# A change to a kernel

A Trainium2 kernel in raw Bass. Each change is traced through the code before it is run; then its result is given, and at the end why.

## The inputs

From the reference program:

~~~python
kernel_name = 'mk_lm_tower_d1_tok_ids512_r4_0ba816'
~~~

The reference program's inputs, by name, type and shape:

~~~text
x: int32 [8, 1024]
L0_tok_w: float32 [50257, 128]
L0_attn_Wq: float32 [128, 128]
L0_attn_Wk: float32 [128, 128]
L0_attn_Wv: float32 [128, 128]
L0_attn_Wo: float32 [128, 128]
L0_ffn_gate_w: float32 [64, 128]
L0_ffn_w1: float32 [64, 128, 64]
L0_ffn_w3: float32 [64, 128, 64]
L0_ffn_w2: float32 [64, 64, 128]
L0_ffn_sw1: float32 [128, 128]
L0_ffn_sw3: float32 [128, 128]
L0_ffn_sw2: float32 [128, 128]
~~~

## The kernel

This version passes the check below. Parts that the changes do not touch are left out, as marked.

~~~python
from contextlib import ExitStack
import concourse.bass as bass
from concourse import mybir
F32, BF16, I32, U32 = mybir.dt.float32, mybir.dt.bfloat16, mybir.dt.int32, mybir.dt.uint32
ALU = mybir.AluOpType
ACT = mybir.ActivationFunctionType
AX = mybir.AxisListType
P = 128
HEADS, HD = 8, 16
PAIRS = HEADS // 2
W = 64
EPS = 1e-5
SCALE = HD ** -0.5
MASKED = 1e30
CAP, ROUTE_SCALE = 256, 2.5
DEPTH = 4
HEAD_ROUNDS, TAIL_ROUNDS = 3, 3
GATHER, NORM1, PROJ, SCORE, VALUE, ATTN, OUTP, NORM2, GATE, ROUTE, SCATTER = range(11)
def lm_tower(nc, x, tok_w, Wq, Wk, Wv, Wo, gate_w, w1, w3, w2, sw1, sw3, sw2, out):
    BATCH, SEQ = x.shape
    E, D, H = w1.shape
    TILES = BATCH * SEQ // P
    SEQ_TILES = SEQ // P
    LOOPS = TILES // DEPTH - HEAD_ROUNDS
    EPAIRS = E // 2
    GROUPS = TILES // DEPTH
    SLOTS = E * CAP
    ROW = D + 4
    VW = 2 * HD + 1
    ZCOLS = 8 * ROW
    NO_ROW = 2 * BATCH * SEQ
    assert D == P and SEQ_TILES % 8 == 0 and 2 * H == P and E == W
    out_rows = out.rearrange("b s d -> (b s) d")
    xslots = nc.dram_tensor("xslots", [SLOTS, ROW], F32, kind="Internal").ap()
    ytok = nc.dram_tensor("ytok", [2 * BATCH * SEQ, D], F32, kind="Internal").ap()
    ctx = ExitStack()
    with ctx:
        def sb(name, shape, dt=F32):
            return ctx.enter_context(nc.sbuf_tensor(name, shape, dt))
        def sem(name):
            return ctx.enter_context(nc.semaphore(name))
        ident = sb("ident", [P, P])
        identb = sb("identb", [P, P], BF16)
        before = sb("before", [P, P], BF16)
        base = sb("base", [P, E], BF16)
        count = sb("count", [P, E], BF16)
        onesb = sb("onesb", [P, P], BF16)
        masks = sb("masks", [P, 2, 4, W], BF16)
        qscale = sb("qscale", [P, 2])
        limit_at = sb("limit_at", [P, E, 2])
# ... lines 51 to 54 left out
        neghalf = sb("neghalf", [P, 2])
        epscol = sb("epscol", [P, 2])
        zeros = sb("zeros", [P, ZCOLS])
        raw = sb("raw", [P, 4, P])
        wo_perm = sb("wo_perm", [P, P])
# ... lines 60 to 80 left out
        KT = sb("KT", [P, 2, DEPTH, W])
        QT = sb("QT", [P, 2, 2, 2, W])
        V = sb("V", [P, DEPTH, 2, PAIRS * VW])
# ... lines 84 to 92 left out
        top = sb("top", [P, 8])
        topi = sb("topi", [P, 8], U32)
        limit = sb("limit", [P, 3])
        pick = sb("pick", [P, 2, 2, E], BF16)
        rank = sb("rank", [P, 2, E])
        seat, over = sb("seat", [P, 2]), sb("over", [P, 2])
        slot = sb("slot", [P, DEPTH, 2], I32)
        xs = sb("xs", [P, DEPTH, 4, ROW])
        other = sb("other", [P, DEPTH, 4])
        row_f = sb("row_f", [P, DEPTH, 4])
        row_i = sb("row_i", [P, DEPTH, 4], I32)
        w13 = sb("w13", [P, DEPTH, 2, 2, H])
        w2s = sb("w2s", [P, DEPTH, P])
        xsT = sb("xsT", [P, 2, 4 * P])
        silu = sb("silu", [P, 2, 4, H])
        hid = sb("hid", [P, 2, 2, 2, H])
        hidT = sb("hidT", [P, 2, 2 * P])
        ys = sb("ys", [P, DEPTH, 4 * P])
        silu_sh, hid_sh = sb("silu_sh", [P, 2 * P]), sb("hid_sh", [P, 2 * P])
        wait_holder = sb("wait_holder", [P, 1])
        ysel = sb("ysel", [P, DEPTH, DEPTH, 2 * P])
        ps = ctx.enter_context(nc.psum_tensor("ps", [P, 8, 512], F32))
        def S(pair):
            return ps[:, pair, 0:2 * P]
        def PT(half):
            return ps[:, 4 + half, :]
        p_v = ps[:, 4, 0:P]
        p_xT, p_turn, p_x2T = ps[:, 6, 0:P], ps[:, 6, P:3 * P], ps[:, 6, 3 * P:4 * P]
        p_q, p_k, p_log = ps[:, 6, 0:P], ps[:, 6, P:2 * P], ps[:, 6, 2 * P:2 * P + E]
        p_wo, p_rank = ps[:, 7, 0:P], ps[:, 7, P:P + E]
        p_o = ps[:, 7, 0:2 * PAIRS * VW]
        consts_ready = sem("consts_ready")
        pool_setup = sem("pool_setup")
        dve_setup = sem("dve_setup")
        weights_in = sem("weights_in")
        ids_in = sem("ids_in")
        shared_in = sem("shared_in")
        setup_T, ids_ready, ids_T, wo_ready, act_setup = (
            sem("setup_T"), sem("ids_ready"), sem("ids_T"), sem("wo_ready"), sem("act_setup"))
        zeroed, ytok_zeroed = sem("zeroed"), sem("ytok_zeroed")
        id_picked = sem("id_picked")
        gathered = [sem(f"gathered{r}") for r in range(DEPTH)]
# ... lines 135 to 167 left out
        N_IDENT, N_POOL_SETUP, N_DVE_SETUP, N_WEIGHTS, N_ZERO = 2, 16, 16, 5, SLOTS // (P * 8)
        def place(i, u, k):
            s = DEPTH * HEAD_ROUNDS + u - k
            return DEPTH * i + s, i + s // DEPTH, s % DEPTH
        def live(t):
            return not isinstance(t, int) or 0 <= t < TILES
        def past(t, lag):
            return not isinstance(t, int) or t >= lag
        def rounds(eng, step):
            for i in range(-HEAD_ROUNDS, 0):
                for u in range(DEPTH):
                    step(i, u)
            with eng.Fori(0, LOOPS) as i:
                for u in range(DEPTH):
                    step(i, u)
            for i in range(LOOPS, LOOPS + TAIL_ROUNDS):
                for u in range(DEPTH):
                    step(i, u)
        def tile_cols(t, n=P):
            return bass.ds(t * n, n)
        def pair_rounds(eng, step, depth):
            for u in range(DEPTH):
                step(0, u)
            with eng.Fori(1, EPAIRS // DEPTH) as i:
                for u in range(DEPTH):
                    step(i, u)
            for u in range(depth - 1):
                step(EPAIRS // DEPTH, u)
        def pair_place(i, u, k):
            return DEPTH * i + (u - k), i + (u - k) // DEPTH, (u - k) % DEPTH
        def pair_live(j):
            return not isinstance(j, int) or 0 <= j < EPAIRS
        block = ctx.enter_context(nc.Block())
        @block.sync
        def _(sp):
# ... lines 203 to 207 left out
            def load_weights(j, r):
                sp.dma_start(w13[:, r, :, 0, :], w1[bass.ds(j * 2, 2)].rearrange("e d h -> d e h")).then_inc(w_in[r], 16)
                sp.dma_start(w13[:, r, :, 1, :], w3[bass.ds(j * 2, 2)].rearrange("e d h -> d e h")).then_inc(w_in[r], 16)
                sp.dma_start(w2s[:, r, :], w2[bass.ds(j * 2, 2)].rearrange("e h d -> (e h) d")).then_inc(w_in[r], 16)
            def load_slots(j, r):
                sp.dma_start(xs[:, r, :, :].rearrange("p (e i) f -> p e (i f)", e=2),
                             xslots[bass.ds(j * (2 * CAP), 2 * CAP), :].rearrange("(e p i) f -> p e (i f)", e=2, i=2)
                             ).then_inc(xs_in[r], 16)
            def step(i, u):
                t, q, r = place(i, u, NORM1)
                if live(t):
                    sp.wait_ge(gathered[r], 16 * (q + 1))
                    sp.dma_start(hres[:, tile_cols(t)], hg[:, r, :]).then_inc(res_saved[r], 16)
                t, q, r = place(i, u, GATE)
                if live(t):
                    sp.wait_ge(mix_ready, t + 3)
                    sp.dma_start(x2T_all[:, tile_cols(t)], mixT[:, r % 2, 1, :]).then_inc(x2T_saved[r % 2], 16)
                n = DEPTH * (i + HEAD_ROUNDS) + u - 1
                if isinstance(i, int) and 0 <= n < N_ZERO // 2:
                    for h in (2 * n, 2 * n + 1):
                        sp.dma_start(xslots[h * 8 * P:(h + 1) * 8 * P, :].rearrange("(p a) d -> p (a d)", p=P),
                                     zeros[:, :]).then_inc(zeroed, 16)
                n = DEPTH * (i - LOOPS) + u
                if isinstance(i, int) and 0 <= n < 8:
                    for h in (2 * n, 2 * n + 1):
                        rows = NO_ROW // 16
                        sp.dma_start(ytok[h * rows:(h + 1) * rows, :].rearrange("(p a) d -> p (a d)", p=P),
                                     zeros[:, 0:rows * D // P]).then_inc(ytok_zeroed, 16)
                if isinstance(i, int) and n == 8:
                    sp.dma_start(shared13[:, 0, :], sw1).then_inc(shared_in, 16)
                    sp.dma_start(shared13[:, 1, :], sw3).then_inc(shared_in, 16)
                    sp.dma_start(shared2[:, :], sw2).then_inc(shared_in, 16)
                    for r in range(DEPTH):
                        load_weights(r, r)
            rounds(sp, step)
            for r in range(DEPTH):
                sp.wait_ge(scattered[r], 32 * (TILES // DEPTH))
            for r in range(DEPTH):
                load_slots(r, r)
            def refill(j, r):
                if not isinstance(j, int) or j + DEPTH < EPAIRS:
                    sp.wait_ge(xsT_done, j + 1)
                    sp.wait_ge(tags_read, j + 1)
                    load_slots(j + DEPTH, r)
                if not isinstance(j, int) or 2 <= j < EPAIRS - 2:
                    sp.wait_ge(y_done, j - 1)
                    load_weights(j + 2, (r + 2) % DEPTH)
            for r in range(DEPTH):
# ... lines 256 to 261 left out
            def load_y(g, r):
                sp.dma_start(ysel[:, r, :, :],
                             ytok[bass.ds(g * (2 * DEPTH * P), 2 * DEPTH * P), :].rearrange("(n p k) d -> p n (k d)", p=P, k=2)
                             ).then_inc(y_in[r], 16)
            def store(g):
                sp.wait_ge(complete, g + 1)
                sp.dma_start(out_rows[bass.ds(g * (DEPTH * P), DEPTH * P), :].rearrange("(n p) d -> p n d", p=P),
                             hres[:, tile_cols(g, DEPTH * P)].rearrange("p (n d) -> p n d", d=D)).then_inc(stored, 16)
            for r in range(DEPTH):
                sp.wait_ge(y_out[r], 64 * (EPAIRS // DEPTH))
            for r in range(DEPTH):
                load_y(r, r)
            with sp.Fori(0, GROUPS // DEPTH - 1) as i:
                for r in range(DEPTH):
                    store(DEPTH * i + r)
                    load_y(DEPTH * (i + 1) + r, r)
            for r in range(DEPTH):
                store(GROUPS - DEPTH + r)
            sp.wait_ge(stored, 16 * GROUPS)
            sp.wait_ge(zeroed, 16 * N_ZERO)
            sp.wait_ge(ytok_zeroed, 16 * 16)
        @block.gpsimd
        def _(pool):
            done = [0]
            def link(ins):
                done[0] += 1
                ins.then_inc(pool_setup, 1)
                pool.wait_ge(pool_setup, done[0])
            link(pool.memset(ident[:, :], 0.0))
            link(pool.affine_select(out=ident[:, :], in_=ident[:, :], compare_op=ALU.not_equal, fill=1.0, base=0,
                                    pattern=[[-1, P]], channel_multiplier=1))
            assert done[0] == N_IDENT
            pool.memset(zeros[:, :], 0.0).then_inc(consts_ready, 1)
            link(pool.memset(onesb[:, :], 1.0))
            link(pool.memset(masks[:, :, :, :], 0.0))
            for half in range(2):
                rows = slice(half * W, half * W + W)
                for n, c in ((0, 2), (1, 1), (1, 2)):
                    pool.affine_select(out=masks[rows, n, c, :], in_=masks[rows, n, c, :], compare_op=ALU.is_ge,
                                       fill=MASKED, base=-1, pattern=[[1, W]], channel_multiplier=-1)
                for n, c in ((0, 0), (0, 3), (1, 0), (1, 3)):
                    ins = pool.affine_select(out=masks[rows, n, c, :], in_=masks[rows, n, c, :], compare_op=ALU.is_ge,
                                             fill=MASKED, base=0, pattern=[[-1, W]], channel_multiplier=1)
                link(ins)
            pool.wait_ge(id_picked, DEPTH)
            for r in range(DEPTH):
                pool.indirect_dma_start(out=hg[:, r, :], out_offset=None, in_=tok_w[:, :],
                                        in_offset=bass.IndirectOffsetOnAxis(ap=row_id[:, r:r + 1], axis=0)
                                        ).then_inc(gathered[r], 16)
            link(pool.memset(masks[:, 0, 1, :], MASKED))
            link(pool.affine_select(out=before[:, :], in_=onesb[:, :], compare_op=ALU.is_ge, fill=0.0, base=-1,
                                    pattern=[[1, P]], channel_multiplier=-1))
            link(pool.iota(expert_noi[:, :], pattern=[[1, E]], base=0, channel_multiplier=0))
            link(pool.iota(tagsi[:, :], pattern=[[2 * P, TILES]], base=-NO_ROW, channel_multiplier=2))
            link(pool.memset(neghalf[:, :], -0.5))
            link(pool.memset(epscol[:, :], EPS))
            link(pool.memset(limit[:, :], 0.0))
            link(pool.memset(count[:, :], 0.0))
# ... lines 320 to 322 left out
            def step(i, u):
                t, q, r = place(i, u, GATHER)
                if live(t) and past(t, DEPTH):
                    pool.wait_ge(id_picked, t + 1)
                    pool.wait_ge(xn_ready, t - DEPTH + 1)
                    pool.wait_ge(res_saved[r], 16 * q)
                t, q, r = place(i, u, SCATTER)
                if live(t):
                    pool.wait_ge(slot_ready, t + 1)
                    if isinstance(t, int) and t == 0:
                        pool.wait_ge(zeroed, 16 * N_ZERO)
                a, _, ar = place(i, u, NORM1)
                b, _, _ = place(i, u, NORM2)
                if live(a) or live(b):
# ... lines 337 to 339 left out
                    if live(b):
                        pool.wait_ge(aggr2, b + 1)
                    pool.tensor_tensor(rs[:, ar % 2, 0, lo:hi], mv[:, ar % 2, lo:hi, 1], epscol[:, lo:hi],
                                       ALU.add).then_inc(var_ready, 1)
                    pool.wait_ge(var_ready, a + 1)
                    pool.tensor_tensor(rs[:, ar % 2, 1, lo:hi], rs[:, ar % 2, 0, lo:hi], neghalf[:, lo:hi],
                                       ALU.pow).then_inc(rstd, 1)
                t, q, r = place(i, u, SCATTER)
                if live(t):
                    pool.wait_ge(rank_done, t + 1)
                    pool.tensor_tensor(count[:, :], count[:, :], pick[:, r % 2, 0, :], ALU.add).then_inc(counted_first, 1)
                    pool.wait_ge(counted_first, t + 1)
                    pool.tensor_tensor(count[:, :], count[:, :], pick[:, r % 2, 1, :], ALU.add).then_inc(counted, 1)
                t, q, r = place(i, u, GATHER)
                if live(t) and past(t, DEPTH):
                    pool.indirect_dma_start(out=hg[:, r, :], out_offset=None, in_=tok_w[:, :],
                                            in_offset=bass.IndirectOffsetOnAxis(ap=row_id[:, r:r + 1], axis=0)
                                            ).then_inc(gathered[r], 16)
                t, q, r = place(i, u, SCATTER)
                if live(t):
                    for k in range(2):
                        pool.indirect_dma_start(out=xslots[:, :],
                                                out_offset=bass.IndirectOffsetOnAxis(ap=slot[:, r, k:k + 1], axis=0),
                                                in_=x2[:, r, :], in_offset=None, bounds_check=SLOTS - 1,
                                                oob_is_err=False).then_inc(scattered[r], 16)
            rounds(pool, step)
            pool.wait_ge(ytok_zeroed, 16 * 16)
            pool.engine_nop().then_inc(held, 1)
            with pool.Fori(0, EPAIRS // DEPTH) as i:
                for r in range(DEPTH):
                    j = DEPTH * i + r
                    pool.wait_ge(held, j + 1)
                    pool.wait_ge(row_ready, j + 1)
                    pool.wait_ge(y_ready, 2 * (j + 1))
                    pool.tensor_tensor(wait_holder[:, :], neghalf[:, 0:1], epscol[:, 0:1], ALU.add).then_inc(held, 1)
                    for n in range(4):
                        pool.indirect_dma_start(out=ytok[:, :],
                                                out_offset=bass.IndirectOffsetOnAxis(ap=row_i[:, r, n:n + 1], axis=0),
                                                in_=ys[:, r, n * P:(n + 1) * P], in_offset=None, bounds_check=NO_ROW - 1,
                                                oob_is_err=False).then_inc(y_out[r], 16)
        @block.tensor
        def _(pe):
            pe.wait_ge(pool_setup, N_IDENT)
            pe.wait_ge(ids_ready, 1)
            pe.transpose(ps[:, 3, 0:TILES], ids_f[:, :], ident[0:TILES, 0:TILES]).then_inc(ids_T, 1)
            pe.wait_ge(weights_in, 16 * N_WEIGHTS)
# ... lines 386 to 393 left out
            def score(i, u, half):
                t, q, r = place(i, u, SCORE)
                if not live(t):
                    return
                pe.wait_ge(qk_ready, t + 1)
                c = 4 * W
                if r == 0:
                    start = (t % SEQ_TILES == 0) if isinstance(t, int) else (i & 1)
                    c = 4 * W - start * (4 * W)
                pairs = (2 * half, 2 * half + 1)
                for pair in pairs:
                    pe.matmul(S(pair), identb[:, :], masks[:, :, :, :].rearrange("p n w k -> p (n w k)")[:, bass.ds(c, 4 * W)], start=True, stop=False)
                for blk in range(2):
                    last = r if blk else (r - 1) % DEPTH
                    for pair in pairs:
                        rows = slice(32 * pair, 32 * pair + 32)
                        keys = KT[rows, :, :, :].rearrange("p f t k -> p (f t) k")[:, r:DEPTH + last + 1:DEPTH + last - r, :]
                        mm = pe.matmul(S(pair)[:, blk * P:(blk + 1) * P],
                                       QT[rows, r % 2, blk, :, :].rearrange("p a q -> p (a q)"), keys,
                                       start=False, stop=(blk == 1))
                mm.then_inc(s_done[half], 1)
            def turn_probs(t, r, half):
                pe.wait_ge(p_ready[half], t + 1)
                if past(t, 1):
                    pe.wait_ge(pT_ready[half], t)
                for n in range(4):
                    mm = pe.transpose(PT(half)[:, n * P:(n + 1) * P], prob[:, r % 2, half, n * P:(n + 1) * P], ident[:, :])
                mm.then_inc(pT_done[half], 1)
# ... lines 422 to 484 left out
                    if live(h):
                        pe.wait_ge(rank_read, h + 1)
                    pe.wait_ge(v_ready, e + 1)
                    for half in range(2):
                        pe.wait_ge(pT_ready[half], e + 1)
                        for n in range(2):
                            for blk in range(2):
                                pair = 2 * half + n
                                o0 = (blk * PAIRS + pair) * VW
                                k0 = (2 * n + blk) * P
                                mm = pe.matmul(p_o[:, o0:o0 + VW], probT[:, half, k0:k0 + P],
                                               V[:, er, blk, pair * VW:(pair + 1) * VW], start=True, stop=True)
                    mm.then_inc(o_done, 1)
            rounds(pe, step)
            pe.wait_ge(attn_ready, TILES)
            pe.wait_ge(shared_in, 48)
            for b in range(2):
                pe.wait_ge(x2T_saved[b], 16 * (TILES // 2))
            def pair_step(i, u):
                j, q, r = pair_place(i, u, 0)
                if pair_live(j):
                    pe.wait_ge(xs_in[r], 16 * (q + 1))
                    if past(j, 2):
                        pe.wait_ge(xsT_ready, j - 1)
                    for s in range(4):
                        mm = pe.transpose(ps[:, r % 2, s * P:(s + 1) * P], xs[:, r, s, 0:D], ident[:, :])
                    mm.then_inc(xsT_done, 1)
                j, q, r = pair_place(i, u, 1)
                if pair_live(j):
                    pe.wait_ge(sh_hid_ready, j + 1)
                    for n in range(2):
                        mm = pe.matmul(ps[:, 7, n * P:(n + 1) * P], hid_sh[:, n * P:(n + 1) * P], shared2[:, :],
                                       start=True, stop=True)
                    mm.then_inc(sh_done, 1)
                    pe.wait_ge(w_in[r], 48 * (q + 1))
                    pe.wait_ge(xsT_ready, j + 1)
                    if past(j, 2):
                        pe.wait_ge(hid_ready, j - 1)
                    for s in range(4):
                        mm = pe.matmul(ps[:, 2 + r % 2, s * P:(s + 1) * P], xsT[:, r % 2, s * P:(s + 1) * P],
                                       w13[:, r, s // 2, :, :], start=True, stop=True)
                    mm.then_inc(up_done, 1)
                j, q, r = pair_place(i, u, 0)
                if pair_live(j):
                    if past(j, 1):
                        pe.wait_ge(sh_added, j)
                    for n in range(2):
                        mm = pe.matmul(ps[:, 7, n * 2 * P:(n + 1) * 2 * P], shared13[:, n, :], x2T_all[:, tile_cols(j, 2 * P)],
                                       start=True, stop=True)
                    mm.then_inc(sh_up_done, 1)
                j, q, r = pair_place(i, u, 2)
                if pair_live(j):
                    pe.wait_ge(hid_ready, j + 1)
                    if past(j, 1):
                        pe.wait_ge(hidT_ready, j)
                    for n in range(2):
                        mm = pe.transpose(ps[:, 4, n * P:(n + 1) * P],
                                          hid[:, r % 2, n, :, :].rearrange("p e h -> p (e h)"), ident[:, :])
                    mm.then_inc(hidT_done, 1)
                j, q, r = pair_place(i, u, 3)
                if pair_live(j):
                    pe.wait_ge(hidT_ready, j + 1)
                    if past(j, 1):
                        pe.wait_ge(y_ready, 2 * j)
                    for n in range(2):
                        for e in range(2):
                            rows = slice(e * H, (e + 1) * H)
                            c = (r % 2) * 2 * P + n * P
                            mm = pe.matmul(ps[:, 5 + e, c:c + P], hidT[rows, r % 2, n * P:(n + 1) * P],
                                           w2s[rows, r, :], start=True, stop=True)
                    mm.then_inc(y_done, 1)
            pair_rounds(pe, pair_step, 4)
        @block.vector
        def _(dve):
            done = [0]
            def mark(ins):
                done[0] += 1
                ins.then_inc(dve_setup, 1)
            def link(ins):
                mark(ins)
                dve.wait_ge(dve_setup, done[0])
            dve.wait_ge(ids_in, 16)
            dve.tensor_copy(ids_f[:, :], ids_i[:, :]).then_inc(ids_ready, 1)
            dve.wait_ge(ids_T, 1)
            mark(dve.tensor_copy(idsT[:, :], ps[:, 3, 0:TILES]))
            dve.tensor_copy(row_id[:, :], ps[:, 3, 0:DEPTH]).then_inc(id_picked, DEPTH)
            dve.wait_ge(weights_in, 16 * N_WEIGHTS)
            dve.tensor_copy(wo_perm[:, :].rearrange("o (a b d) -> o a b d", a=2, b=PAIRS),
                            raw[:, 3, :].rearrange("o (b a d) -> o a b d", a=2, b=PAIRS)).then_inc(wo_ready, 1)
            mark(dve.memset(V[:, :, :, :], 1.0))
            mark(dve.memset(KT[:, :, :, :], 0.0))
# ... lines 576 to 592 left out
            def row_low(t, r, half):
                if live(t):
                    dve.wait_ge(s_done[half], t + 1)
                    scores = ps[:, 2 * half:2 * half + 2, 0:2 * P].rearrange("p n (b k) -> p n b k", b=2)
                    dve.tensor_reduce(low[:, r % 2, 2 * half:2 * half + 2, :], scores, AX.X, ALU.min
                                      ).then_inc(low_ready[half], 1)
            def step(i, u):
# ... lines 600 to 605 left out
                ab = ar % 2
                if live(gt) and past(gt, DEPTH):
                    dve.wait_ge(gathered[gr], 16 * gq)
                    dve.tensor_copy(row_id[:, gr:gr + 1], idsT[:, bass.ds(gt, 1)]).then_inc(id_picked, 1)
                if live(at):
                    dve.wait_ge(gathered[ar], 16 * (aq + 1))
# ... lines 612 to 636 left out
                if live(et):
# ... lines 638 to 640 left out
                    for a in range(2):
                        rows = slice(a * W, (a + 1) * W)
                        ins = dve.tensor_tensor(
                            attn[rows, er % 2, :, a * W:(a + 1) * W].rearrange("p b (g d) -> p b g d", d=HD),
                            o[rows, :, :, a * HD:(a + 1) * HD],
                            rr[rows].unsqueeze(3).to_broadcast([W, 2, PAIRS, HD]), ALU.mult)
                    ins.then_inc(attn_ready, 1)
                if live(t):
# ... lines 649 to 691 left out
                    dve.wait_ge(over_ready, h + 1)
                    dve.scalar_tensor_tensor(slot[:, hr, :], over[:, :], float(2 * SLOTS), seat[:, :], ALU.mult,
                                             ALU.add).then_inc(slot_ready, 1)
                row_low(st, sr, 1)
            rounds(dve, step)
            dve.wait_ge(top_saved, TILES)
            dve.reciprocal(best_all[:, :], top_all[:, :]).then_inc(gains, 1)
            dve.wait_ge(gains, 1)
            best = best_all[:, :].rearrange("p (t k) -> p t k", k=2)
            dve.scalar_tensor_tensor(sum_all[:, :], best[:, :, 0], -1e-20, best[:, :, 1], ALU.add, ALU.add).then_inc(gains, 1)
            dve.wait_ge(gains, 2)
            dve.reciprocal(inv_all[:, :], sum_all[:, :]).then_inc(gains, 1)
            dve.wait_ge(gains, 3)
            dve.scalar_tensor_tensor(gain_all[:, :].rearrange("p (t k) -> p t k", k=2), best, ROUTE_SCALE,
                                     inv_all[:, :].unsqueeze(2).to_broadcast([P, TILES, 2]), ALU.mult, ALU.mult
                                     ).then_inc(gains, 1)
            dve.wait_ge(gains, 4)
            limit_at_flat = limit_at[:, :, :].rearrange("p e i -> p (e i)")
            def pair_step(i, u):
                j, q, r = pair_place(i, u, 0)
                if pair_live(j):
                    dve.wait_ge(xs_in[r], 16 * (q + 1))
                    dve.tensor_tensor(other[:, r, :], xs[:, r, :, D + 1], limit_at_flat[:, tile_cols(j, 4)],
                                      ALU.not_equal).then_inc(other_ready, 1)
                j, q, r = pair_place(i, u, 1)
                if pair_live(j):
                    dve.wait_ge(sh_done, j + 1)
                    dve.tensor_tensor(hres[:, tile_cols(j, 2 * P)], ps[:, 7, 0:2 * P], hres[:, tile_cols(j, 2 * P)],
                                      ALU.add).then_inc(sh_added, 1)
                j, q, r = pair_place(i, u, 0)
                if pair_live(j):
                    dve.wait_ge(other_ready, j + 1)
                    dve.scalar_tensor_tensor(row_f[:, r, :], other[:, r, :], float(NO_ROW), xs[:, r, :, D], ALU.add,
                                             ALU.add).then_inc(tags_read, 1)
                j, q, r = pair_place(i, u, 1)
                if pair_live(j):
                    b = r % 2
                    up = ps[:, 2 + b, :].rearrange("p (s a h) -> p s a h", s=4, a=2)
                    dve.wait_ge(silu_ready, j + 1)
                    if past(j, 2):
                        dve.wait_ge(hidT_done, j - 1)
                    dve.tensor_tensor(hid[:, b, :, :, :].rearrange("p n e h -> p e n h"),
                                      up[:, :, 1, :].rearrange("p (e n) h -> p e n h", e=2),
                                      silu[:, b, :, :].rearrange("p (e n) h -> p e n h", e=2),
                                      ALU.mult).then_inc(hid_ready, 1)
                j, q, r = pair_place(i, u, 0)
                if pair_live(j):
                    dve.wait_ge(sh_silu_ready, j + 1)
                    dve.tensor_tensor(hid_sh[:, :], ps[:, 7, 2 * P:4 * P], silu_sh[:, :], ALU.mult).then_inc(sh_hid_ready, 1)
                j, q, r = pair_place(i, u, 3)
                if pair_live(j):
                    dve.wait_ge(tags_read, j + 1)
                    if past(j, DEPTH):
                        dve.wait_ge(y_out[r], 64 * q)
                    dve.tensor_copy(row_i[:, r, :], row_f[:, r, :]).then_inc(row_ready, 1)
                    dve.wait_ge(y_done, j + 1)
                    dve.tensor_copy(ys[:, r, 0:2 * P], ps[:, 5, (r % 2) * 2 * P:(r % 2 + 1) * 2 * P]).then_inc(y_ready, 1)
            pair_rounds(dve, pair_step, 4)
            dve.wait_ge(sh_added, EPAIRS)
            with dve.Fori(0, GROUPS // DEPTH) as i:
                for r in range(DEPTH):
                    g = DEPTH * i + r
                    dve.wait_ge(y_in[r], 16 * (i + 1))
                    for k in range(2):
                        if k:
                            dve.wait_ge(first_added, g + 1)
                        for n in range(DEPTH):
                            t = DEPTH * g + n
                            ins = dve.scalar_tensor_tensor(hres[:, tile_cols(t)], ysel[:, r, n, k * P:(k + 1) * P],
                                                           gain_all[:, bass.ds(2 * t + k, 1)], hres[:, tile_cols(t)],
                                                           ALU.mult, ALU.add)
                        ins.then_inc(complete if k else first_added, 1)
        @block.scalar
        def _(act):
            act.wait_ge(setup_T, 1)
            for n, wT in enumerate((WqT, WkT, WvT)):
                ins = act.copy(wT[:, :], ps[:, 0, n * P:(n + 1) * P])
            ins.then_inc(act_setup, 1)
            act.wait_ge(dve_setup, N_DVE_SETUP)
            def exps(t, r, half):
                if live(t):
                    act.wait_ge(low_ready[half], t + 1)
                    for n in range(2):
                        pair = 2 * half + n
                        for blk in range(2):
                            k0 = (2 * n + blk) * P
                            ins = act.activation(prob[:, r % 2, half, k0:k0 + P], S(pair)[:, blk * P:(blk + 1) * P], ACT.Exp,
                                                 bias=low[:, r % 2, pair, blk:blk + 1], scale=-1.0)
                    ins.then_inc(p_ready[half], 1)
            def copy_pT(i, u, half):
                t, q, r = place(i, u, VALUE)
                if live(t):
                    act.wait_ge(pT_done[half], t + 1)
                    if past(t, 1):
                        act.wait_ge(o_done, t)
                    act.copy(probT[:, half, :], PT(half)).then_inc(pT_ready[half], 1)
            def step(i, u):
# ... lines 789 to 809 left out
                if live(f) or live(g):
                    ins = None
                    if live(f):
                        for a in range(2):
                            rows = slice(a * W, (a + 1) * W)
                            ins = act.copy(mixT[rows, fr % 2, 0, :].rearrange("p (b q) -> p b q", b=2),
                                           p_turn[rows].rearrange("p (b a q) -> p b a q", b=2, a=2)[:, :, a, :])
                    if live(g):
                        ins = act.copy(mixT[:, fr % 2, 1, :], p_x2T)
# ... lines 819 to 827 left out
                    act.wait_ge(qk_done, c + 1)
                    if past(c, 2):
                        act.wait_ge(s_done[1], c - 1)
                    for a in range(2):
                        act.activation(QT[:, cr % 2, :, a, :], p_q.rearrange("p (b q) -> p b q", b=2), ACT.Identity,
                                       scale=qscale[:, a:a + 1])
                    act.copy(KT[:, :, cr, :], p_k.rearrange("p (f k) -> p f k", f=2)).then_inc(qk_ready, 1)
                if live(g):
                    act.activation(elog[:, gr % 2, :], p_log, ACT.Exp, scale=-1.0).then_inc(elog_ready, 1)
                if live(c):
                    act.wait_ge(v_done, c + 1)
                    if past(c, DEPTH - 1):
                        act.wait_ge(o_done, c - DEPTH + 2)
                    for rows, r, blk in ((slice(0, P), cr, 1), (slice(0, W), cr, 0), (slice(W, P), (cr + 1) % DEPTH, 0)):
                        ins = act.copy(V[rows, r, blk, :].rearrange("p (g c) -> p g c", c=VW)[:, :, 0:2 * HD],
                                       p_v[rows].rearrange("p (g c) -> p g c", c=2 * HD))
                    ins.then_inc(v_ready, 1)
                exps(d, dr, 1)
            rounds(act, step)
            def pair_step(i, u):
                j, q, r = pair_place(i, u, 0)
                if pair_live(j):
                    act.wait_ge(xsT_done, j + 1)
                    if past(j, 2):
                        act.wait_ge(up_done, j - 1)
                    act.copy(xsT[:, r % 2, :], ps[:, r % 2, :]).then_inc(xsT_ready, 1)
                j, q, r = pair_place(i, u, 1)
                if pair_live(j):
                    act.wait_ge(up_done, j + 1)
                    if past(j, 2):
                        act.wait_ge(hid_ready, j - 1)
                    act.activation(silu[:, r % 2, :, :],
                                   ps[:, 2 + r % 2, :].rearrange("p (s a h) -> p s a h", s=4, a=2)[:, :, 0, :],
                                   ACT.Silu).then_inc(silu_ready, 1)
                j, q, r = pair_place(i, u, 0)
                if pair_live(j):
                    act.wait_ge(sh_up_done, j + 1)
                    if past(j, 1):
                        act.wait_ge(sh_hid_ready, j)
                    act.activation(silu_sh[:, :], ps[:, 7, 0:2 * P], ACT.Silu).then_inc(sh_silu_ready, 1)
                j, q, r = pair_place(i, u, 2)
                if pair_live(j):
                    act.wait_ge(hidT_done, j + 1)
                    if past(j, 2):
                        act.wait_ge(y_done, j - 1)
                    act.copy(hidT[:, r % 2, :], ps[:, 4, 0:2 * P]).then_inc(hidT_ready, 1)
                j, q, r = pair_place(i, u, 3)
                if pair_live(j):
                    act.wait_ge(y_done, j + 1)
                    if past(j, DEPTH):
                        act.wait_ge(y_out[r], 64 * q)
                    act.copy(ys[:, r, 2 * P:4 * P], ps[:, 6, (r % 2) * 2 * P:(r % 2 + 1) * 2 * P]).then_inc(y_ready, 1)
            pair_rounds(act, pair_step, 4)
_INS = ['x', 'L0_tok_w', 'L0_attn_Wq', 'L0_attn_Wk', 'L0_attn_Wv', 'L0_attn_Wo', 'L0_ffn_gate_w', 'L0_ffn_w1',
        'L0_ffn_w3', 'L0_ffn_w2', 'L0_ffn_sw1', 'L0_ffn_sw3', 'L0_ffn_sw2']
_OUTS = [((8, 1024, 128), 'float32')]
def kernel(**inputs):
    import numpy as _np
    import concourse.bacc as _bacc
    from concourse import mybir as _mybir
    from concourse.bass_utils import run_bass_kernel_spmd as _run
    nc = _bacc.Bacc("TRN2", target_bir_lowering=False, num_devices=1)
    arrays, args = {}, []
    for name in _INS:
        a = _np.ascontiguousarray(inputs[name])
        arrays[f"in_{name}_dram"] = a
        args.append(nc.dram_tensor(f"in_{name}_dram", a.shape, _mybir.dt.from_np(a.dtype), kind="ExternalInput").ap())
    for i, (shape, dtype) in enumerate(_OUTS):
        dt = _mybir.dt.from_np(_np.dtype(dtype))
        args.append(nc.dram_tensor(f"out_{i}_dram", shape, dt, kind="ExternalOutput").ap())
    lm_tower(nc, *args)
    r = _run(nc, [arrays], core_ids=[0])
    return r.results[0]["out_0_dram"]
~~~

## The check

Each version is built for the chip and then run in the instruction-level simulator with its race detector on. The run must end, and the outputs must be finite and agree with the reference within bounds. A version can fail by a data race, a semaphore race, a deadlock, NaN or inf, wrong values, a read of memory that it has not written, or a refusal by the build. The simulator fills memory that was never written with NaN and refuses most reads of bytes that still belong to an earlier tile.

## Change 1, to the kernel above

~~~diff
--- before.py
+++ after.py
@@ -16,6 +16,8 @@
 DEPTH = 4
 HEAD_ROUNDS, TAIL_ROUNDS = 3, 3
 GATHER, NORM1, PROJ, SCORE, VALUE, ATTN, OUTP, NORM2, GATE, ROUTE, SCATTER = range(11)
+LOAD, UP, TURN, DOWN = range(4)
+SHARED = 3
 def lm_tower(nc, x, tok_w, Wq, Wk, Wv, Wo, gate_w, w1, w3, w2, sw1, sw3, sw2, out):
     BATCH, SEQ = x.shape
     E, D, H = w1.shape
@@ -27,8 +29,10 @@
     SLOTS = E * CAP
     ROW = D + 4
     VW = 2 * HD + 1
+    NO_ROW = 2 * BATCH * SEQ
+    ZERO_ROUNDS = LOOPS + TAIL_ROUNDS
+    YROWS = NO_ROW // ZERO_ROUNDS
     ZCOLS = 8 * ROW
-    NO_ROW = 2 * BATCH * SEQ
     assert D == P and SEQ_TILES % 8 == 0 and 2 * H == P and E == W
     out_rows = out.rearrange("b s d -> (b s) d")
     xslots = nc.dram_tensor("xslots", [SLOTS, ROW], F32, kind="Internal").ap()
@@ -109,7 +113,7 @@
         hidT = sb("hidT", [P, 2, 2 * P])
         ys = sb("ys", [P, DEPTH, 4 * P])
         silu_sh, hid_sh = sb("silu_sh", [P, 2 * P]), sb("hid_sh", [P, 2 * P])
-        wait_holder = sb("wait_holder", [P, 1])
+        wait_holder, warm = sb("wait_holder", [P, 1]), sb("warm", [P, 1])
         ysel = sb("ysel", [P, DEPTH, DEPTH, 2 * P])
         ps = ctx.enter_context(nc.psum_tensor("ps", [P, 8, 512], F32))
         def S(pair):
@@ -227,13 +231,10 @@
                     for h in (2 * n, 2 * n + 1):
                         sp.dma_start(xslots[h * 8 * P:(h + 1) * 8 * P, :].rearrange("(p a) d -> p (a d)", p=P),
                                      zeros[:, :]).then_inc(zeroed, 16)
-                n = DEPTH * (i - LOOPS) + u
-                if isinstance(i, int) and 0 <= n < 8:
-                    for h in (2 * n, 2 * n + 1):
-                        rows = NO_ROW // 16
-                        sp.dma_start(ytok[h * rows:(h + 1) * rows, :].rearrange("(p a) d -> p (a d)", p=P),
-                                     zeros[:, 0:rows * D // P]).then_inc(ytok_zeroed, 16)
-                if isinstance(i, int) and n == 8:
+                if u == 0 and not (isinstance(i, int) and i < 0):
+                    sp.dma_start(ytok[bass.ds(i * YROWS, YROWS), :].rearrange("(p a) d -> p (a d)", p=P),
+                                 zeros[:, 0:YROWS * D // P]).then_inc(ytok_zeroed, 16)
+                if isinstance(i, int) and i == -1 and u == DEPTH - 1:
                     sp.dma_start(shared13[:, 0, :], sw1).then_inc(shared_in, 16)
                     sp.dma_start(shared13[:, 1, :], sw3).then_inc(shared_in, 16)
                     sp.dma_start(shared2[:, :], sw2).then_inc(shared_in, 16)
@@ -279,7 +280,7 @@
                 store(GROUPS - DEPTH + r)
             sp.wait_ge(stored, 16 * GROUPS)
             sp.wait_ge(zeroed, 16 * N_ZERO)
-            sp.wait_ge(ytok_zeroed, 16 * 16)
+            sp.wait_ge(ytok_zeroed, 16 * ZERO_ROUNDS)
         @block.gpsimd
         def _(pool):
             done = [0]
@@ -363,7 +364,7 @@
                                                 in_=x2[:, r, :], in_offset=None, bounds_check=SLOTS - 1,
                                                 oob_is_err=False).then_inc(scattered[r], 16)
             rounds(pool, step)
-            pool.wait_ge(ytok_zeroed, 16 * 16)
+            pool.wait_ge(ytok_zeroed, 16 * ZERO_ROUNDS)
             pool.engine_nop().then_inc(held, 1)
             with pool.Fori(0, EPAIRS // DEPTH) as i:
                 for r in range(DEPTH):
@@ -501,7 +502,7 @@
             for b in range(2):
                 pe.wait_ge(x2T_saved[b], 16 * (TILES // 2))
             def pair_step(i, u):
-                j, q, r = pair_place(i, u, 0)
+                j, q, r = pair_place(i, u, LOAD)
                 if pair_live(j):
                     pe.wait_ge(xs_in[r], 16 * (q + 1))
                     if past(j, 2):
@@ -509,7 +510,7 @@
                     for s in range(4):
                         mm = pe.transpose(ps[:, r % 2, s * P:(s + 1) * P], xs[:, r, s, 0:D], ident[:, :])
                     mm.then_inc(xsT_done, 1)
-                j, q, r = pair_place(i, u, 1)
+                j, q, r = pair_place(i, u, SHARED + 1)
                 if pair_live(j):
                     pe.wait_ge(sh_hid_ready, j + 1)
                     for n in range(2):
@@ -524,7 +525,7 @@
                         mm = pe.matmul(ps[:, 2 + r % 2, s * P:(s + 1) * P], xsT[:, r % 2, s * P:(s + 1) * P],
                                        w13[:, r, s // 2, :, :], start=True, stop=True)
                     mm.then_inc(up_done, 1)
-                j, q, r = pair_place(i, u, 0)
+                j, q, r = pair_place(i, u, SHARED)
                 if pair_live(j):
                     if past(j, 1):
                         pe.wait_ge(sh_added, j)
@@ -532,7 +533,7 @@
                         mm = pe.matmul(ps[:, 7, n * 2 * P:(n + 1) * 2 * P], shared13[:, n, :], x2T_all[:, tile_cols(j, 2 * P)],
                                        start=True, stop=True)
                     mm.then_inc(sh_up_done, 1)
-                j, q, r = pair_place(i, u, 2)
+                j, q, r = pair_place(i, u, TURN)
                 if pair_live(j):
                     pe.wait_ge(hid_ready, j + 1)
                     if past(j, 1):
@@ -541,7 +542,7 @@
                         mm = pe.transpose(ps[:, 4, n * P:(n + 1) * P],
                                           hid[:, r % 2, n, :, :].rearrange("p e h -> p (e h)"), ident[:, :])
                     mm.then_inc(hidT_done, 1)
-                j, q, r = pair_place(i, u, 3)
+                j, q, r = pair_place(i, u, DOWN)
                 if pair_live(j):
                     pe.wait_ge(hidT_ready, j + 1)
                     if past(j, 1):
@@ -553,7 +554,7 @@
                             mm = pe.matmul(ps[:, 5 + e, c:c + P], hidT[rows, r % 2, n * P:(n + 1) * P],
                                            w2s[rows, r, :], start=True, stop=True)
                     mm.then_inc(y_done, 1)
-            pair_rounds(pe, pair_step, 4)
+            pair_rounds(pe, pair_step, SHARED + 2)
         @block.vector
         def _(dve):
             done = [0]
@@ -708,22 +709,22 @@
             dve.wait_ge(gains, 4)
             limit_at_flat = limit_at[:, :, :].rearrange("p e i -> p (e i)")
             def pair_step(i, u):
-                j, q, r = pair_place(i, u, 0)
+                j, q, r = pair_place(i, u, LOAD)
                 if pair_live(j):
                     dve.wait_ge(xs_in[r], 16 * (q + 1))
                     dve.tensor_tensor(other[:, r, :], xs[:, r, :, D + 1], limit_at_flat[:, tile_cols(j, 4)],
                                       ALU.not_equal).then_inc(other_ready, 1)
-                j, q, r = pair_place(i, u, 1)
+                j, q, r = pair_place(i, u, SHARED + 1)
                 if pair_live(j):
                     dve.wait_ge(sh_done, j + 1)
                     dve.tensor_tensor(hres[:, tile_cols(j, 2 * P)], ps[:, 7, 0:2 * P], hres[:, tile_cols(j, 2 * P)],
                                       ALU.add).then_inc(sh_added, 1)
-                j, q, r = pair_place(i, u, 0)
+                j, q, r = pair_place(i, u, LOAD)
                 if pair_live(j):
                     dve.wait_ge(other_ready, j + 1)
                     dve.scalar_tensor_tensor(row_f[:, r, :], other[:, r, :], float(NO_ROW), xs[:, r, :, D], ALU.add,
                                              ALU.add).then_inc(tags_read, 1)
-                j, q, r = pair_place(i, u, 1)
+                j, q, r = pair_place(i, u, UP)
                 if pair_live(j):
                     b = r % 2
                     up = ps[:, 2 + b, :].rearrange("p (s a h) -> p s a h", s=4, a=2)
@@ -734,11 +735,11 @@
                                       up[:, :, 1, :].rearrange("p (e n) h -> p e n h", e=2),
                                       silu[:, b, :, :].rearrange("p (e n) h -> p e n h", e=2),
                                       ALU.mult).then_inc(hid_ready, 1)
-                j, q, r = pair_place(i, u, 0)
+                j, q, r = pair_place(i, u, SHARED)
                 if pair_live(j):
                     dve.wait_ge(sh_silu_ready, j + 1)
                     dve.tensor_tensor(hid_sh[:, :], ps[:, 7, 2 * P:4 * P], silu_sh[:, :], ALU.mult).then_inc(sh_hid_ready, 1)
-                j, q, r = pair_place(i, u, 3)
+                j, q, r = pair_place(i, u, DOWN)
                 if pair_live(j):
                     dve.wait_ge(tags_read, j + 1)
                     if past(j, DEPTH):
@@ -746,7 +747,7 @@
                     dve.tensor_copy(row_i[:, r, :], row_f[:, r, :]).then_inc(row_ready, 1)
                     dve.wait_ge(y_done, j + 1)
                     dve.tensor_copy(ys[:, r, 0:2 * P], ps[:, 5, (r % 2) * 2 * P:(r % 2 + 1) * 2 * P]).then_inc(y_ready, 1)
-            pair_rounds(dve, pair_step, 4)
+            pair_rounds(dve, pair_step, SHARED + 2)
             dve.wait_ge(sh_added, EPAIRS)
             with dve.Fori(0, GROUPS // DEPTH) as i:
                 for r in range(DEPTH):
@@ -844,14 +845,15 @@
                     ins.then_inc(v_ready, 1)
                 exps(d, dr, 1)
             rounds(act, step)
+            act.activation(warm[:, :], epscol[:, 0:1], ACT.Silu)
             def pair_step(i, u):
-                j, q, r = pair_place(i, u, 0)
+                j, q, r = pair_place(i, u, LOAD)
                 if pair_live(j):
                     act.wait_ge(xsT_done, j + 1)
                     if past(j, 2):
                         act.wait_ge(up_done, j - 1)
                     act.copy(xsT[:, r % 2, :], ps[:, r % 2, :]).then_inc(xsT_ready, 1)
-                j, q, r = pair_place(i, u, 1)
+                j, q, r = pair_place(i, u, UP)
                 if pair_live(j):
                     act.wait_ge(up_done, j + 1)
                     if past(j, 2):
@@ -859,25 +861,25 @@
                     act.activation(silu[:, r % 2, :, :],
                                    ps[:, 2 + r % 2, :].rearrange("p (s a h) -> p s a h", s=4, a=2)[:, :, 0, :],
                                    ACT.Silu).then_inc(silu_ready, 1)
-                j, q, r = pair_place(i, u, 0)
+                j, q, r = pair_place(i, u, SHARED)
                 if pair_live(j):
                     act.wait_ge(sh_up_done, j + 1)
                     if past(j, 1):
                         act.wait_ge(sh_hid_ready, j)
                     act.activation(silu_sh[:, :], ps[:, 7, 0:2 * P], ACT.Silu).then_inc(sh_silu_ready, 1)
-                j, q, r = pair_place(i, u, 2)
+                j, q, r = pair_place(i, u, TURN)
                 if pair_live(j):
                     act.wait_ge(hidT_done, j + 1)
                     if past(j, 2):
                         act.wait_ge(y_done, j - 1)
                     act.copy(hidT[:, r % 2, :], ps[:, 4, 0:2 * P]).then_inc(hidT_ready, 1)
-                j, q, r = pair_place(i, u, 3)
+                j, q, r = pair_place(i, u, DOWN)
                 if pair_live(j):
                     act.wait_ge(y_done, j + 1)
                     if past(j, DEPTH):
                         act.wait_ge(y_out[r], 64 * q)
                     act.copy(ys[:, r, 2 * P:4 * P], ps[:, 6, (r % 2) * 2 * P:(r % 2 + 1) * 2 * P]).then_inc(y_ready, 1)
-            pair_rounds(act, pair_step, 4)
+            pair_rounds(act, pair_step, SHARED + 2)
 _INS = ['x', 'L0_tok_w', 'L0_attn_Wq', 'L0_attn_Wk', 'L0_attn_Wv', 'L0_attn_Wo', 'L0_ffn_gate_w', 'L0_ffn_w1',
         'L0_ffn_w3', 'L0_ffn_w2', 'L0_ffn_sw1', 'L0_ffn_sw3', 'L0_ffn_sw2']
 _OUTS = [((8, 1024, 128), 'float32')]
~~~

### Trace

1. Hunks in order.
   - Constants `LOAD, UP, TURN, DOWN = 0..3` and `SHARED = 3`.
   - `ZERO_ROUNDS` and `YROWS` are added and `NO_ROW` moves up.
   - A new SBUF column `warm`.
   - SP: the `ytok` zeroing becomes one DMA per round from i = 0, and the shared and first expert weights load at i = -1, u = 3.
   - The `ytok_zeroed` waits on SP and Pool become `16 * ZERO_ROUNDS`.
   - PE `pair_step`: place 0 becomes `LOAD`, place 1 becomes `SHARED + 1`, the second place 0 becomes `SHARED`, then `TURN` and `DOWN`; depth 4 becomes 5.
   - DVE: `LOAD`, `SHARED + 1`, `LOAD`, `UP`, `SHARED`, `DOWN`; depth 5.
   - ACT: a `warm` Silu, then `LOAD`, `UP`, `SHARED`, `TURN`, `DOWN`; depth 5.

2. Sizes. Out is (8, 1024, 128), so TILES = 64, LOOPS = 16 - 3 = 13 and ZERO_ROUNDS = 16. NO_ROW = 16384 and YROWS = 1024. With E = W = 64, EPAIRS = 32. `NO_ROW` is defined before `YROWS` uses it, and `LOOPS` stands above both in the function. The names resolve.

3. Do the new `ytok` DMAs cover everything? Rounds i = 0..12 in the `Fori` and 13..15 in the tail give 16 DMAs at `u == 0`. Rows are `i * 1024` to `i * 1024 + 1023`, the last ending at 16383. The source is `zeros[:, 0:1024]`, and `ZCOLS` = 8 * 132 = 1056, so it fits. Each DMA adds 16, 256 in all, and both waits ask for `16 * ZERO_ROUNDS` = 256. Waiting for the full total avoids what the Trainium skill's DMA page warns of when several DMAs share one semaphore. Pool waits for it before its first scatter into `ytok`. Closed.

4. Do the earlier weight loads overwrite anything live? They write `shared13`, `shared2`, `w13` and `w2s`, each its own SBUF tensor. The printed readers are all in PE's pair loop, behind `shared_in` 48 and `w_in[r]` 48 * (q + 1). The condition `i == -1 and u == DEPTH - 1` is met once, since the head rounds run i = -3..-1. Three DMAs on `shared_in` give 48, and three per r give 48 on `w_in[r]`. No gap here.

5. `warm` reads `epscol[:, 0:1]`, written by `link(pool.memset(epscol[:, :], EPS))`. Pool waits for that increment before its `rounds`, and then produces `rstd`. The ACT `rounds` end after work that depends on it, through the normalised tiles and `s_done`; the `xn` lines are partly left out. `warm` has no other reader, and is 4 bytes per partition. An activation on SBUF operands with an SBUF output is legal on ScalarE.

6. PE blocks, read in full. The place-1 block of the passing code holds two pieces of work under one `if pair_live(j)`: the shared-expert down matmul (`pe.wait_ge(sh_hid_ready, j + 1)` ... `sh_done`), and the routed up matmul (`pe.wait_ge(w_in[r], ...)`, `pe.wait_ge(xsT_ready, j + 1)` ... `up_done`). The diff changes the one `pair_place` line above both. Is a new `pair_place(i, u, UP)` inserted between them? The hunk headers are `-509,7 +510,7` and `-524,7 +525,7`: the offset is +1 on both sides, so no line was added between. The routed up matmul therefore also runs at lag 4 on PE, while DVE and ACT run their `UP` at lag 1.

7. Moving only the shared part would be consistent: `SHARED` at lag 3 precedes `SHARED + 1` at lag 4 on PE, DVE and ACT. The routed chain is `xsT_ready` → `up_done` → `silu_ready` → `hid_ready` → `hidT_done` → `hidT_ready` → `y_done`. On PE `TURN` stays at lag 2 and `DOWN` at lag 3, both before the lag at which `up_done` is now given. The question is whether PE reaches lag 4 of pair 0 at all.

8. PE by hand, position s = 4i + u.
   - s = 0: LOAD j = 0 transposes into bank 0, `xsT_done` = 1. `SHARED + 1` gives j = -4, `SHARED` j = -3, `TURN` -2, `DOWN` -3: none live, because `pair_rounds` passes the int i = 0.
   - s = 1: LOAD j = 1 into bank 1, `xsT_done` = 2. The others are still negative.
   - s = 2: LOAD j = 2 has `past(2, 2)`, so it waits `xsT_ready` >= 1. It then transposes, `xsT_done` = 3. `SHARED + 1` is j = -2 and `SHARED` is j = -1, both skipped. `TURN` is j = 0 and live: `pe.wait_ge(hid_ready, j + 1)` asks for 1.
   - The up matmul of j = 0 would be issued at s = 4 (i = 1, u = 0, first trip of the `Fori`), after this wait.

9. ACT by hand.
   - s = 0: `xsT_done` >= 1 is met, the copy gives `xsT_ready` = 1. `UP` is j = -1, and the rest are skipped.
   - s = 1: copy j = 1, `xsT_ready` = 2. `UP` j = 0: `act.wait_ge(up_done, j + 1)` asks for 1. `up_done` is incremented only by PE's up matmul, so ACT stops here.

10. DVE by hand.
   - s = 0: `other` and `row_f` of pair 0, `tags_read` = 1; no shared block is live.
   - s = 1: the same for pair 1, then `UP` j = 0: `dve.wait_ge(silu_ready, j + 1)` asks for 1. ACT gives it only after `up_done` >= 1. DVE stops, with `hid_ready` at 0.

11. Can another increment free one of them? `hid_ready` has one producer, the DVE multiply; `silu_ready` has one, ACT's Silu into `silu`; `up_done` has one, PE at lag 4. The cycle is PE(TURN 0) ← DVE(UP 0) ← ACT(UP 0) ← PE(up matmul 0, later in PE's own stream). Each of these waits blocks its engine's own stream. The Trainium skill's hang page calls this an unsatisfiable set of semaphore waits.

12. Remaining engines. Pool stops at `row_ready` >= 1, which DVE gives at s = 3. SP refills wait `tags_read`, which stops at 2, and after the refills SP waits `y_out[r]`. Neither can increment a semaphore in the cycle.

13. Other lag changes, briefly. Bank 7 is shared by `SHARED` and `SHARED + 1` only, and `sh_added` still guards its reuse. Depth 5 drains s = 32..35, so lag 4 ends at j = 31: the counts are complete. Nothing there fails sooner.

14. Weighing. The zeroing, weight loads and `warm` trace clean on the printed lines. The cycle of step 11 does not depend on schedule or data: it is met by pair 0 at PE position 2, once the attention rounds end. No race found on the printed lines precedes it. The forecast is a deadlock in the expert phase.

Verdict before the run: it deadlocks (chance of passing: 2 in 100).

### Result

The version deadlocked.

~~~text
DeadlockException: Deadlock detected!
simulate(): machine quiescent with 16 timeline(s) still parked — deadlock:
  Core 0: PE waits for DVE, DVE waits for ACT, ACT waits for PE.
  The program has branches, so an instruction said to be still to come may never run.
  Core 0: PE is stuck at I-2180 (Matmult, kernel.py:542): hid_ready (Sem188) is 0 and must be >= 1. DVE I-3424 (TensorTensor, kernel.py:734) woul
~~~

## Trying a fix

Steps 6 to 11 found it. PE's stop at kernel.py:542 on `hid_ready` 0 is step 8's TURN wait of pair 0; the PE, DVE, ACT ring is step 11's cycle. The message is cut within PE's entry, where it names DVE's instruction. PE lacks its own `UP` place ahead of the routed matmuls.

~~~diff
--- before.py
+++ after.py
@@ -518,4 +518,6 @@
                                        start=True, stop=True)
                     mm.then_inc(sh_done, 1)
+                j, q, r = pair_place(i, u, UP)
+                if pair_live(j):
                     pe.wait_ge(w_in[r], 48 * (q + 1))
                     pe.wait_ge(xsT_ready, j + 1)
~~~

PE now gives `up_done` for pair 0 at position 1, before TURN asks for `hid_ready` at position 2. The shared blocks keep lags 3 and 4, and every wait then looks to an earlier position or an earlier block of the same one. Bank 7, `xsT` and `hid` keep their guards. The remaining risk is a fault that the deadlock hid, in the `ytok` zeroing or the early weight loads. Chance of passing: 91 in 100.

The patched version passed the check.

The run confirms that the cycle is gone and that no fault was hidden behind it in the simulator; the patched version was not run on a chip. The patch cures the fault and takes back no part of the change: the shared work keeps its later lags. PE held the one misplaced block, so no other printed place needs mending. The `ytok` zeroing, the early weight loads and `warm` passed together, none tested alone.

## Why change 1 failed

The rule comes from the code and the message: an engine parked on a wait does not reach a later instruction of its own stream that the wait depends on. In the first kernel the literal 1 put both pieces of work under the shared `if pair_live(j):` at lag 1, ahead of PE's later stages, so one `pair_place` line served both. A chip would hang too (not run): the Trainium skill's hang page lists an unsatisfiable set of semaphore waits as a cause.

The trace in hindsight. The forecast was right. Step 6 decided it, by using the hunk offsets to show that no `UP` line was inserted before the routed matmul; steps 8 to 11 then gave the ring that the message names. Step 7 names ACT for `SHARED + 1`, a stage that ACT does not have, which changes nothing. Step 5 leaned in part on left-out normalisation lines, and said so. The first result settles the deadlock; the patched version, which keeps the zeroing, early weight loads and `warm`, settles those doubts for the simulator only.

To carry over. When software-pipeline stages are renumbered, check every block under a changed `pair_place` line for work of another stage, and compare the lag of each producer with that of its consumers on every engine.
